# A change to a kernel

A Trainium2 kernel in Tile for eight cores. Each change is traced through the code before it is run; then its result is given, and at the end why.

## The inputs

From the reference program:

~~~python
kernel_name = 'mk_adaln_d1_jaxref_r4_a360af'
~~~

The reference program's inputs, by name, type and shape, before any split over the cores:

~~~text
L0_attn_x: bfloat16 [4, 1024, 512]
L0_attn_w_qkv: bfloat16 [1536, 512]
L0_attn_w_proj: bfloat16 [512, 512]
L0_attn_b_proj: bfloat16 [512]
L0_ffn_gate_w: bfloat16 [8, 512]
L0_ffn_router_bias: bfloat16 [8]
L0_ffn_W1: bfloat16 [8, 512, 352]
L0_ffn_W3: bfloat16 [8, 512, 352]
L0_ffn_W2: bfloat16 [8, 352, 512]
L0_ffn_sw1: bfloat16 [704, 512]
L0_ffn_sw3: bfloat16 [704, 512]
L0_ffn_sw2: bfloat16 [512, 704]
L0_c: bfloat16 [4, 512]
L0_wmod: bfloat16 [512, 3072]
~~~

## The kernel

This version passes the check below.

~~~python
from concourse import mybir
import concourse.bass as bass
from concourse.kernels.custom_comms.operand import get_peer_info
from concourse.libnrt import ArmIdentity, PhysicalAddress, TRN2_NUM_CORES_PER_NODE, logical_to_physical_core_id
ACT = mybir.ActivationFunctionType
ALU = mybir.AluOpType
ET = mybir.EngineType
BF = mybir.dt.bfloat16
F32 = mybir.dt.float32
F32R = mybir.dt.float32r
U32 = mybir.dt.uint32
def input_shard_spec():
    return {
        "L0_attn_x": (("core_a", "core_b"), "hbm", None),
        "L0_c": (("core_a", "core_b"), None),
    }
def bass_arm(k):
    return ArmIdentity(k, n=TRN2_NUM_CORES_PER_NODE)
def root_of(arm):
    return PhysicalAddress.from_phys(logical_to_physical_core_id(arm.logical - arm.logical % 8, arm.node_id_4), node_id=arm.node_id_4)
def kernel(tc, ins, outs):
    nc = tc.nc
    out = outs[0][:, :, :].rearrange("b n c -> (b n) c")
    x_in = ins["L0_attn_x"][0]
    GROUPS = [list(range(8))]
    pid = nc.vector.partition_id()
    pb = nc.vector.snap((pid // 2) * 2, min_val=0, max_val=6)
    with (
        tc.sbuf_pool(name="wp", bufs=1) as wp,
        tc.sbuf_pool(name="act", bufs=1) as ap,
        tc.psum_pool(name="ps", bufs=1) as ps,
        tc.manual_schedule(engines={ET.PE}),
    ):
        def mm(shape=(128, 512), dt=F32):
            return ps.tile(list(shape), dt, name="mm", tag="mm", bufs=4)
        def tp(shape, dt):
            return ps.tile(list(shape), dt, name="tp", tag="tp", bufs=2)
        def sm(shape):
            return ps.tile(list(shape), F32, name="sm", tag="sm", bufs=2)
        x = ap.tile([128, 4, 512], BF, name="x", tag="x")
        nc.sync.dma_start(out=x[:], in_=x_in.rearrange("(t p) c -> p t c", p=128))
        cc = ap.tile([128, 4], BF, name="cc")
        nc.scalar.dma_start(out=cc[:], in_=ins["L0_c"][0].rearrange("(k p) -> p k", p=128), allow_slow_non_contiguous=True)
        wq_n = ap.tile([128, 12, 512], BF, name="wq_n", tag="t24")
        wmod = ap.tile([128, 4, 3072], BF, name="wmod", tag="wmod")
        wpj_n = ap.tile([128, 4, 512], BF, name="wpj_n", tag="wpj_n")
        wq_v = ins["L0_attn_w_qkv"][:, :].rearrange("(o p) c -> p o c", p=128)
        wmod_v = ins["L0_wmod"][:, :].rearrange("(k p) n -> p k n", p=128)
        nc.sync.dma_start(out=wq_n[:, 4:8], in_=wq_v[:, 4:8])
        nc.scalar.dma_start(out=wmod[:, :, 0:1024], in_=wmod_v[:, :, 0:1024])
        nc.sync.dma_start(out=wq_n[:, 8:12], in_=wq_v[:, 8:12])
        nc.scalar.dma_start(out=wq_n[:, 0:4], in_=wq_v[:, 0:4])
        nc.sync.dma_start(out=wpj_n[:], in_=ins["L0_attn_w_proj"][:, :].rearrange("(o p) c -> p o c", p=128))
        bp1 = ap.tile([1, 512], BF, name="bp1")
        nc.scalar.dma_start(out=bp1[:], in_=ins["L0_attn_b_proj"][:].rearrange("(o c) -> o c", o=1))
        nc.sync.dma_start(out=wmod[:, :, 1024:1536], in_=wmod_v[:, :, 1024:1536])
        rbB = ap.tile([128, 8], BF, name="rbB")
        nc.scalar.dma_start(out=rbB[:], in_=ins["L0_ffn_router_bias"][:].partition_broadcast(128))
        gw_n = ap.tile([8, 512], BF, name="gw_n")
        nc.scalar.dma_start(out=gw_n[:], in_=ins["L0_ffn_gate_w"][:, :])
        nc.sync.dma_start(out=wmod[:, :, 1536:3072], in_=wmod_v[:, :, 1536:3072])
        sw2_n = ap.tile([128, 4, 704], BF, name="sw2_n", tag="hs")
        nc.scalar.dma_start(out=sw2_n[:], in_=ins["L0_ffn_sw2"][:, :].rearrange("(o p) c -> p o c", p=128))
        idf = wp.tile([128, 128], F32, name="idf")
        nc.gpsimd.memset(idf[:], 0.0)
        nc.gpsimd.affine_select(out=idf[:], in_=idf[:], compare_op=ALU.not_equal, fill=1.0, base=0,
                                pattern=[[-1, 128]], channel_multiplier=1)
        idb = wp.tile([128, 128], BF, name="idb")
        nc.gpsimd.tensor_copy(idb[:], idf[:])
        iota8 = wp.tile([128, 8], F32, name="iota8")
        nc.gpsimd.iota(iota8[:], pattern=[[1, 8]], base=0, channel_multiplier=0, allow_small_or_imprecise_dtypes=True)
        oneb = wp.tile([128, 128], BF, name="oneb")
        nc.gpsimd.memset(oneb[:], 1.0)
        ltri = wp.tile([128, 128], BF, name="ltri")
        nc.gpsimd.affine_select(out=ltri[:], in_=oneb[:], compare_op=ALU.is_gt, fill=0.0, base=0,
                                pattern=[[1, 128]], channel_multiplier=-1)
        one8 = wp.tile([128, 8], F32, name="one8")
        nc.gpsimd.memset(one8[:], 1.0)
        mhalf = wp.tile([128, 1], F32, name="mhalf")
        nc.gpsimd.memset(mhalf[:], -0.5)
        self_f = ap.tile([48, 4, 4, 32], F32, name="self_f", tag="w2k", bufs=2)
        nc.gpsimd.memset(self_f[:], 0.0)
        for b0 in (0, 32):
            nc.gpsimd.affine_select(out=self_f[:], in_=self_f[:], compare_op=ALU.not_equal, fill=1.0, base=-b0,
                                    pattern=[[-4, 4], [-1, 4], [0, 32]], channel_multiplier=1)
        selr = wp.tile([48, 4, 128], F32R, name="selr")
        nc.vector.tensor_copy(selr[:], self_f[:].rearrange("r c h i -> r c (h i)"))
        warm = ap.tile([128, 1], F32, name="warm")
        nc.scalar.activation(warm[:], mhalf[:], ACT.Silu)
        cs = ap.tile([128, 4], F32, name="cs")
        nc.scalar.activation(cs[:], cc[:], ACT.Silu)
        chl = ap.tile([128, 4, 2], BF, name="chl")
        nc.vector.tensor_copy(chl[:, :, 0], cs[:])
        nc.vector.tensor_tensor(chl[:, :, 1], cs[:], chl[:, :, 0], ALU.subtract)
        crep = ap.tile([128, 4, 2, 128], BF, name="crep", tag="c2k")
        nc.vector.tensor_copy(crep[:], chl[:].unsqueeze(3).to_broadcast([128, 4, 2, 128]))
        def ln_stats(src, name):
            st = ap.tile([128, 4, 6], F32, name=name + "st")
            mv = ap.tile([128, 4, 2], F32, name=name + "mv")
            rs = ap.tile([128, 4], F32, name=name + "rs")
            nm = ap.tile([128, 4], F32, name=name + "nm")
            return st, mv, rs, nm
        def ln_tile(src, dst, bufs, t):
            st, mv, rs, nm = bufs
            nc.vector.bn_stats(st[:, t, :], src)
            nc.vector.bn_aggr(mv[:, t, :], st[:, t, :])
            nc.vector.tensor_scalar_add(mv[:, t, 1:2], mv[:, t, 1:2], 1e-5)
            nc.gpsimd.tensor_tensor(rs[:, t:t + 1], mv[:, t, 1:2], mhalf[:], ALU.pow)
            nc.vector.scalar_tensor_tensor(nm[:, t:t + 1], mv[:, t, 0:1], -1.0, rs[:, t:t + 1], ALU.mult, ALU.mult)
            nc.scalar.activation(dst[:, t, :], src, ACT.Identity, bias=nm[:, t:t + 1], scale=rs[:, t:t + 1])
        z1 = ap.tile([128, 4, 512], F32, name="z1", tag="z")
        b1 = ln_stats(x, "l1")
        st1, mv1, rs1, nm1 = b1
        for t in range(4):
            nc.vector.bn_stats(st1[:, t, :], x[:, t, :])
            nc.vector.bn_aggr(mv1[:, t, :], st1[:, t, :])
        nc.vector.tensor_scalar_add(mv1[:, :, 1], mv1[:, :, 1], 1e-5)
        nc.gpsimd.tensor_tensor(rs1[:], mv1[:, :, 1], mhalf[:].to_broadcast([128, 4]), ALU.pow)
        nc.vector.scalar_tensor_tensor(nm1[:], mv1[:, :, 0], -1.0, rs1[:], ALU.mult, ALU.mult)
        for t in range(4):
            if t % 2:
                nc.vector.tensor_scalar(z1[:, t, :], x[:, t, :], rs1[:, t:t + 1], nm1[:, t:t + 1], ALU.mult, ALU.add)
            else:
                nc.scalar.activation(z1[:, t, :], x[:, t, :], ACT.Identity, bias=nm1[:, t:t + 1], scale=rs1[:, t:t + 1])
        wqT = ap.tile([128, 4, 1536], F32R, name="wqT", tag="wqT")
        flip = [0]
        def evac(dst, src):
            flip[0] ^= 1
            if flip[0]:
                nc.vector.tensor_copy(dst, src)
            else:
                nc.scalar.copy(dst, src)
        def trans_w(nat, nblk, dst, tail=None):
            sizes = [128] * nblk
            if tail:
                sizes[-1] = tail
            for k in range(4):
                for b0 in range(0, nblk, 8):
                    bl = list(range(b0, min(b0 + 8, nblk)))
                    pt = tp([128, 1024], BF)
                    n = 0
                    for b in bl:
                        s = sizes[b]
                        nc.tensor.transpose(pt[:, n:n + s], nat[0:s, b, k * 128:(k + 1) * 128], idb[0:s, 0:s])
                        n += s
                    evac(dst[:, k, b0 * 128:b0 * 128 + n], pt[:, 0:n])
        def trans_q(j):
            for k in range(4):
                pt = tp([128, 512], BF)
                for o in range(4):
                    nc.tensor.transpose(pt[:, o * 128:(o + 1) * 128], wq_n[:, 4 * j + o, k * 128:(k + 1) * 128], idb[:])
                evac(wqT[:, k, j * 512:(j + 1) * 512], pt[:])
        trans_q(1)
        modc = ap.tile([128, 5, 4], F32, name="modc")
        pms = ap.tile([128, 5, 4, 2], F32, name="pms")
        def mods(lo, hi):
            pm = sm([128, 5, 4, 2])
            for i in range(lo, hi):
                j = (0, 1, 3, 4, 5)[i]
                for m in range(4):
                    for k in range(4):
                        nc.tensor.matmul(pm[:, i, m, :], wmod[:, k, j * 512 + m * 128:j * 512 + (m + 1) * 128],
                                         chl[:, k, :], start=k == 0, stop=k == 3)
            nc.vector.tensor_copy(pms[:, lo:hi], pm[:, lo:hi])
            nc.vector.tensor_tensor(modc[:, lo:hi], pms[:, lo:hi, :, 0], pms[:, lo:hi, :, 1], ALU.add)
            for i in (1, 3):
                if lo <= i < hi:
                    nc.vector.tensor_scalar_add(modc[:, i, :], modc[:, i, :], 1.0)
        mods(0, 2)
        hT = ap.tile([128, 4, 512], F32R, name="hT", tag="tC")
        for k in range(4):
            pt = tp([128, 512], F32)
            for t in range(4):
                nc.tensor.transpose(pt[:, t * 128:(t + 1) * 128], z1[:, t, k * 128:(k + 1) * 128], idf[:])
            if k % 2:
                nc.vector.tensor_scalar(hT[:, k, :], pt[:], modc[:, 1, k:k + 1], modc[:, 0, k:k + 1], ALU.mult, ALU.add)
            else:
                nc.scalar.activation(hT[:, k, :], pt[:], ACT.Identity, bias=modc[:, 0, k:k + 1], scale=modc[:, 1, k:k + 1])
        trans_q(2)
        ks = ap.tile([128, 4, 512], F32R, name="ks", tag="tA")
        vs = ap.tile([128, 4, 512], F32R, name="vs", tag="tB")
        for t in range(4):
            pk = mm()
            for k in range(4):
                nc.tensor.matmul(pk[:], hT[:, k, t * 128:(t + 1) * 128], wqT[:, k, 512:1024], start=k == 0, stop=k == 3)
            nc.vector.tensor_relu(ks[:, t, :], pk[:])
            pv = mm()
            for k in range(4):
                nc.tensor.matmul(pv[:], hT[:, k, t * 128:(t + 1) * 128], wqT[:, k, 1024:1536], start=k == 0, stop=k == 3)
            nc.scalar.copy(vs[:, t, :], pv[:])
        onesr = ap.tile([128, 128], F32R, name="onesr")
        nc.vector.tensor_copy(onesr[:], oneb[:])
        pay = ap.tile([128, 4, 34], F32, name="pay")
        pvk = mm()
        pks = sm([128, 4, 2])
        for c in range(4):
            cs_ = slice(c * 128, (c + 1) * 128)
            for t in range(4):
                nc.tensor.matmul(pvk[:, cs_], vs[:, t, cs_], ks[:, t, cs_], start=t == 0, stop=t == 3)
            for t in range(4):
                nc.tensor.matmul(pks[:, c, :], ks[:, t, cs_], onesr[:, 0:2], start=t == 0, stop=t == 3)
        pvk4 = pvk[:].rearrange("p (c q) -> p c q", c=4)
        for h in range(4):
            r = slice(32 * h, 32 * h + 32)
            nc.vector.tensor_copy(pay[r, :, 0:32], pvk4[r, :, r])
        nc.vector.tensor_copy(pay[:, :, 32:34], pks[:])
        every = ap.tile([128, 8, 136], F32, name="every", tag="every")
        with tc.collective(replica_groups=GROUPS, shared_outs=[every[:]], sems=1) as cl:
            (rs_,) = cl.sems
            inc = cl.remote_dma_broadcast_einops(every[:], pay[:].rearrange("p c f -> p (c f)"), remote_sem=rs_, repeat="R p f -> S p R f")
            cl.wait_inc(rs_, inc, acquire=[every[:]])
        trans_q(0)
        qT = ap.tile([128, 4, 512], F32R, name="qT", tag="tD")
        for o in range(4):
            pq = mm()
            for k in range(4):
                nc.tensor.matmul(pq[:], wqT[:, k, o * 128:(o + 1) * 128], hT[:, k, :], start=k == 0, stop=k == 3)
            nc.scalar.activation(qT[:, o, :], pq[:], ACT.Relu)
        wpT = ap.tile([128, 4, 512], F32R, name="wpT", tag="z")
        trans_w(wpj_n, 4, wpT)
        gsB = {}
        for nme, j in (("ga", 2),):
            pg = mm()
            n = 0
            for k in range(4):
                for s in range(2):
                    nc.tensor.matmul(pg[:], crep[:, k, s, :], wmod[:, k, j * 512:(j + 1) * 512], start=n == 0, stop=n == 7)
                    n += 1
            mag = ap.tile([128, 512], F32, name="mag", tag="w2k", bufs=2)
            sg = ap.tile([128, 512], F32, name="sg", tag="w2k", bufs=2)
            gg = wp.tile([128, 512], F32, name=nme)
            nc.vector.tensor_scalar(mag[:], pg[:], -1.0, 0.25, ALU.mult, ALU.max)
            nc.vector.tensor_tensor(mag[:], pg[:], mag[:], ALU.max)
            nc.vector.tensor_scalar(sg[:], pg[:], 0.0, 2.0, ALU.is_ge, ALU.mult)
            nc.vector.scalar_tensor_tensor(gg[:], sg[:], 1.0, mag[:], ALU.subtract, ALU.mult)
            gsB[nme] = gg
        x2 = ap.tile([128, 4, 512], F32, name="x2", tag="tC")
        gab = ap.tile([1, 512], F32R, name="gab", tag="w2k", bufs=2)
        nc.gpsimd.tensor_tensor(gab[:], gsB["ga"][0:1, :], bp1[:], ALU.mult)
        mods(2, 5)
        gbc = wp.tile([128, 4], F32, name="gbc")
        gbt = ap.tile([128, 2, 4], F32, name="gbt")
        nc.vector.tensor_scalar(gbt[:, 0, :], modc[:, 4, :], -1.0, 0.25, ALU.mult, ALU.max)
        nc.vector.tensor_tensor(gbt[:, 0, :], modc[:, 4, :], gbt[:, 0, :], ALU.max)
        nc.vector.tensor_scalar(gbt[:, 1, :], modc[:, 4, :], 0.0, 2.0, ALU.is_ge, ALU.mult)
        nc.vector.scalar_tensor_tensor(gbc[:], gbt[:, 1, :], 1.0, gbt[:, 0, :], ALU.subtract, ALU.mult)
        gT = wp.tile([128, 4, 8], BF, name="gT")
        pgt = tp([128, 32], BF)
        for k in range(4):
            nc.tensor.transpose(pgt[:, k * 8:(k + 1) * 8], gw_n[:, k * 128:(k + 1) * 128], idb[0:8, 0:8])
        nc.vector.tensor_copy(gT[:], pgt[:].rearrange("p (k e) -> p k e", k=4))
        s13 = ap.tile([128, 2, 4, 704], BF, name="s13", tag="s13")
        s1T, s3T = s13[:, 0], s13[:, 1]
        swn = ap.tile([128, 12, 512], BF, name="swn", tag="t24")
        for i, nme in enumerate(("sw1", "sw3")):
            src = ins["L0_ffn_" + nme]
            nc.sync.dma_start(out=swn[:, 6 * i:6 * i + 5, :], in_=src[0:640, :].rearrange("(o p) c -> p o c", p=128))
            nc.sync.dma_start(out=swn[0:64, 6 * i + 5, :], in_=src[640:704, :])
        for o in range(4):
            nc.gpsimd.tensor_scalar(sw2_n[:, o, :], sw2_n[:, o, :], gbc[:, o:o + 1], None, ALU.mult)
        s2T = wp.tile([128, 6, 512], BF, name="s2T")
        def sw_group(g, cp):
            pt = ps.tile([128, 704], BF, name="sm", tag="sm", bufs=2)
            if g < 8:
                for b in range(6):
                    n = 128 if b < 5 else 64
                    nc.tensor.transpose(pt[:, b * 128:b * 128 + n], swn[0:n, 6 * (g // 4) + b, (g % 4) * 128:(g % 4 + 1) * 128], idb[0:n, 0:n])
                cp(s13[:, g // 4, g % 4, :], pt[:])
            else:
                f = g - 8
                w = 128 if f < 5 else 64
                for o in range(4):
                    nc.tensor.transpose(pt[0:w, o * 128:(o + 1) * 128], sw2_n[:, o, f * 128:f * 128 + w], idb[:])
                cp(s2T[0:w, f, :], pt[0:w, 0:512])
        W1f = ap.tile([128, 8 * 1408 + 32], BF, name="W1f", tag="wmod")
        W1 = W1f[:, 0:8 * 1408].rearrange("p (e k h) -> p e k h", e=8, k=4)
        nc.gpsimd.memset(W1f[:, 8 * 1408:], 0.0)
        W3f = wp.tile([128, 8 * 1408 + 32], BF, name="W3f")
        W3 = W3f[:, 0:8 * 1408].rearrange("p (e k h) -> p e k h", e=8, k=4)
        nc.gpsimd.memset(W3f[:, 8 * 1408:], 0.0)
        W2 = ap.tile([128, 8, 3, 512], BF, name="W2", tag="wqT")
        nc.gpsimd.memset(W2[96:128, :, 2, :], 0.0)
        for e in range(8):
            nc.sync.dma_start(out=W1[:, e], in_=ins["L0_ffn_W1"][e].rearrange("(k p) h -> p k h", p=128))
            nc.scalar.dma_start(out=W3[:, e], in_=ins["L0_ffn_W3"][e].rearrange("(k p) h -> p k h", p=128))
            nc.sync.dma_start(out=W2[:, e, 0:2, :], in_=ins["L0_ffn_W2"][e, 0:256, :].rearrange("(k p) h -> p k h", p=128))
            nc.scalar.dma_start(out=W2[0:96, e, 2, :], in_=ins["L0_ffn_W2"][e, 256:352, :])
        BDf = ap.tile([128, 4, 128], F32, name="BDf", tag="w2k", bufs=2)
        nc.gpsimd.memset(BDf[:], 0.0)
        KSf = ap.tile([128, 4, 4], F32, name="KSf")
        nc.gpsimd.memset(KSf[:], 0.0)
        BD = ap.tile([128, 4, 128], F32R, name="BD", tag="c2k")
        KS = ap.tile([128, 4, 4], F32R, name="KS")
        ev = every[:].rearrange("p r (c f) -> p r c f", c=4)
        tot = ap.tile([128, 4, 34], F32, name="tot")
        both = ap.tile([128, 2, 136], F32, name="both")
        nc.vector.tensor_copy(both[:], every[:, bass.ds(pb, 2), :])
        nc.vector.tensor_tensor(tot[:].rearrange("p c f -> p (c f)"), both[:, 0, :], both[:, 1, :], ALU.add)
        for h in range(4):
            r = slice(32 * h, 32 * h + 32)
            nc.vector.tensor_copy(BDf[r, :, r], tot[r, :, 0:32])
            nc.vector.tensor_copy(KSf[r, :, h], tot[r, :, 32])
        nc.vector.tensor_copy(KS[:], KSf[:])
        nc.vector.tensor_copy(BD[:], BDf[:])
        pden = sm([128, 4, 16])
        for t in range(4):
            for c in range(4):
                nc.tensor.matmul(pden[:, t, c * 4:(c + 1) * 4], qT[:, c, t * 128:(t + 1) * 128], KS[:, c, :], start=True, stop=True)
        sw_group(0, nc.scalar.copy)
        rden = ap.tile([128, 4, 16], F32, name="rden")
        nc.vector.tensor_scalar_add(rden[:], pden[:], 1e-15)
        nc.vector.reciprocal(rden[:], rden[:])
        M = ap.tile([128, 4, 512], F32R, name="M", tag="tA")
        for c in range(4):
            pM = mm()
            nc.tensor.matmul(pM[:], BD[:, c, :], wpT[:, c, :], start=True, stop=True)
            nc.vector.tensor_tensor(M[:, c, :], pM[:], gsB["ga"][:], ALU.mult)
        sw_group(1, nc.scalar.copy)
        prd = tp([16, 512], F32)
        for t in range(4):
            nc.tensor.transpose(prd[:, t * 128:(t + 1) * 128], rden[:, t, :], idf[:])
        for g in (2, 3, 4):
            sw_group(g, nc.scalar.copy)
        rdf = ap.tile([16, 512], F32, name="rdf", tag="w2k", bufs=2)
        rdr = ap.tile([48, 512], F32R, name="rdr", tag="rdr")
        nc.vector.memset(rdr[:].bitcast(F32), 0.0)
        nc.vector.tensor_copy(rdf[:], prd[:])
        nc.vector.tensor_copy(rdr[0:16, :], rdf[:])
        nc.vector.tensor_tensor(rdr[32:48, :], rdf[:], rdr[0:16, :], ALU.subtract)
        qn = ap.tile([128, 4, 512], F32R, name="qn", tag="tB")
        for c in range(4):
            pB = mm()
            nc.tensor.matmul(pB[:], selr[:, c, :], rdr[:], start=True, stop=True)
            nc.vector.tensor_tensor(qn[:, c, :], pB[:], qT[:, c, :], ALU.mult)
        for g in (5, 6, 7):
            sw_group(g, nc.scalar.copy)
        z2 = ap.tile([128, 4, 512], F32, name="z2", tag="z")
        b2 = ln_stats(x2, "l2")
        z2b = ap.tile([128, 4, 512], BF, name="z2b", tag="every")
        pas = []
        for t in range(4):
            pa = mm()
            pas.append(pa)
            nc.tensor.matmul(pa[:], idb[:], x[:, t, :], start=True, stop=False)
            nc.tensor.matmul(pa[:], onesr[0:1, :], gab[:], start=False, stop=False)
            for c in range(4):
                nc.tensor.matmul(pa[:], qn[:, c, t * 128:(t + 1) * 128], M[:, c, :], start=False, stop=c == 3)
            ln_tile(pa[:], z2, b2, t)
        hh = ap.tile([128, 4, 512], BF, name="hh")
        hl = ap.tile([128, 4, 512], BF, name="hl", tag="hl")
        for k in range(4):
            pt = tp([128, 512], F32)
            for t in range(4):
                nc.tensor.transpose(pt[:, t * 128:(t + 1) * 128], z2[:, t, k * 128:(k + 1) * 128], idf[:])
            hm = ap.tile([128, 512], F32, name="hm", tag="w2k", bufs=2)
            nc.scalar.activation(hm[:], pt[:], ACT.Identity, bias=modc[:, 2, k:k + 1], scale=modc[:, 3, k:k + 1])
            nc.vector.tensor_copy(hh[:, k, :], hm[:])
            nc.scalar.copy(x2[:, k, :], pas[k][:])
            nc.vector.tensor_tensor(hl[:, k, :], hm[:], hh[:, k, :], ALU.subtract)
        iota_s = ap.tile([128, 1024], mybir.dt.float16, name="iota_s", tag="rdr")
        nc.gpsimd.iota(iota_s[:], pattern=[[1, 1024]], base=0, channel_multiplier=0, allow_small_or_imprecise_dtypes=True)
        plg = sm([128, 4, 8])
        for t in range(4):
            n = 0
            for src in (hh, hl):
                for k in range(4):
                    nc.tensor.matmul(plg[:, t, :], src[:, k, t * 128:(t + 1) * 128], gT[:, k, :], start=n == 0, stop=n == 7)
                    n += 1
        for t in range(4):
            nc.gpsimd.tensor_copy(z2b[:, t, :], z2[:, t, :])
        for g in range(8, 14):
            sw_group(g, nc.scalar.copy)
        sc = ap.tile([128, 4, 8], F32, name="sc")
        nc.scalar.activation(sc[:], plg[:], ACT.Tanh, scale=0.5)
        nc.vector.tensor_scalar(sc[:], sc[:], 0.5, 0.5, ALU.mult, ALU.add)
        sel = ap.tile([128, 4, 8], F32, name="sel")
        nc.vector.tensor_tensor(sel[:], sc[:], rbB[:].unsqueeze(1).to_broadcast([128, 4, 8]), ALU.add)
        mx = ap.tile([128, 4, 8], F32, name="mx")
        mi = ap.tile([128, 4, 8], U32, name="mi")
        for t in range(4):
            nc.vector.max(mx[:, t, :], sel[:, t, :])
            nc.vector.max_index(mi[:, t, :], mx[:, t, :], sel[:, t, :])
        mif = ap.tile([128, 4, 2], F32, name="mif")
        nc.vector.tensor_copy(mif[:], mi[:, :, 0:2])
        io = iota8[:].unsqueeze(1).to_broadcast([128, 4, 8])
        M12 = ap.tile([128, 2, 4, 8], F32, name="M12")
        for j in range(2):
            nc.vector.tensor_tensor(M12[:, j], io, mif[:, :, j:j + 1].to_broadcast([128, 4, 8]), ALU.is_equal)
        maskb = ap.tile([128, 4, 8], BF, name="maskb")
        nc.vector.tensor_tensor(maskb[:], M12[:, 0], M12[:, 1], ALU.add)
        hs = ap.tile([128, 6, 512], BF, name="hs", tag="hs")
        def glu(dst, w, lh1, lh3, eng):
            pa_, pb_ = mm(), mm()
            for k in range(4):
                nc.tensor.matmul(pa_[0:w, :], lh1(k), hh[:, k, :], start=k == 0, stop=k == 3)
            for k in range(4):
                nc.tensor.matmul(pb_[0:w, :], lh3(k), hh[:, k, :], start=k == 0, stop=k == 3)
            sl_ = ap.tile([128, 512], BF, name="sl_", bufs=2)
            nc.scalar.activation(sl_[0:w, :], pa_[0:w, :], ACT.Silu)
            if eng is nc.gpsimd:
                sb_ = ap.tile([128, 512], BF, name="sb_", tag="w2k", bufs=2)
                nc.scalar.copy(sb_[0:w, :], pb_[0:w, :])
                eng.tensor_tensor(dst, sb_[0:w, :], sl_[0:w, :], ALU.mult)
            else:
                eng.tensor_tensor(dst, pb_[0:w, :], sl_[0:w, :], ALU.mult)
        def shared_up(f):
            w = 128 if f < 5 else 64
            glu(hs[0:w, f, :], w, lambda k: s1T[:, k, f * 128:f * 128 + w], lambda k: s3T[:, k, f * 128:f * 128 + w],
                nc.gpsimd if f < 4 else nc.vector)
        shared_up(0)
        prk = sm([128, 5, 8])
        for t in range(4):
            for j in range(t):
                nc.tensor.matmul(prk[:, t, :], oneb[:], maskb[:, j, :], start=j == 0, stop=False)
            nc.tensor.matmul(prk[:, t, :], ltri[:], maskb[:, t, :], start=t == 0, stop=True)
        for t in range(4):
            nc.tensor.matmul(prk[:, 4, :], oneb[:], maskb[:, t, :], start=t == 0, stop=t == 3)
        rk = ap.tile([128, 5, 8], F32, name="rk")
        nc.vector.tensor_copy(rk[:], prk[:])
        cum = ap.tile([128, 8], F32, name="cum")
        nc.vector.tensor_tensor_scan(cum[:], one8[:], rk[:, 4, :], 0.0, ALU.mult, ALU.add)
        nc.vector.tensor_tensor(cum[:], cum[:], rk[:, 4, :], ALU.subtract)
        pe_ = ap.tile([128, 4, 8], F32, name="pe_")
        nc.vector.tensor_tensor(pe_[:], rk[:, 0:4, :], cum[:].unsqueeze(1).to_broadcast([128, 4, 8]), ALU.add)
        t12 = ap.tile([128, 2, 4, 8], F32, name="t12")
        nc.vector.tensor_tensor(t12[:], M12[:], pe_[:].unsqueeze(1).to_broadcast([128, 2, 4, 8]), ALU.mult)
        posf = ap.tile([128, 2, 4], F32, name="posf")
        nc.vector.tensor_reduce(posf[:], t12[:], mybir.AxisListType.X, ALU.add)
        oh = [ap.tile([128, 4, 1024], BF, name=f"oh{j}", tag=("tA", "tB")[j]) for j in range(2)]
        ohs = ap.tile([128, 4, 1024], BF, name="ohs", tag="z")
        with tc.high_priority():
            for t in range(4):
                for j in range(2):
                    nc.vector.tensor_scalar(oh[j][:, t, :], iota_s[:], posf[:, j, t:t + 1], None, ALU.is_equal)
                nc.vector.tensor_tensor(ohs[:, t, :], oh[0][:, t, :], oh[1][:, t, :], ALU.add)
        cnt = ap.tile([1, 2, 8], mybir.dt.int32, name="cnt")
        nc.vector.tensor_scalar_max(cnt[:, 0, :], rk[0:1, 4, :], 1.0)
        nc.vector.tensor_copy(cnt[:, 1, :], cum[0:1, :])
        gt = ap.tile([128, 2, 4], F32, name="gt")
        nc.vector.tensor_tensor(t12[:], M12[:], sc[:].unsqueeze(1).to_broadcast([128, 2, 4, 8]), ALU.mult)
        nc.vector.tensor_reduce(gt[:], t12[:], mybir.AxisListType.X, ALU.add)
        gs = ap.tile([128, 4], F32, name="gs")
        nc.vector.tensor_tensor(gs[:], gt[:, 0, :], gt[:, 1, :], ALU.add)
        nc.vector.tensor_scalar_max(gs[:], gs[:], 1e-12)
        nc.vector.reciprocal(gs[:], gs[:])
        gtb = ap.tile([128, 2, 4], BF, name="gtb")
        nc.vector.tensor_tensor(gtb[:], gt[:], gs[:].unsqueeze(1).to_broadcast([128, 2, 4]), ALU.mult)
        pe_sh = []
        def load_extent(eng, e):
            c = eng.value_load(cnt[0:1, 0, e:e + 1], min_val=1, max_val=512)
            reg = eng.shape_register(e)
            eng.move_shape([reg], [[(1, c)]])
            return reg
        shared_up(1)
        shared_up(2)
        for e in range(4):
            pe_sh.append(load_extent(nc.tensor, e))
        shared_up(3)
        zsc = ap.tile([128, 4, 1536], BF, name="zsc")
        nc.gpsimd.memset(zsc[:, :, 1024:1536], 0.0)
        for hf in range(2):
            pts = [mm() for _ in range(4)]
            for e in range(4 + 2 * hf, 6 + 2 * hf):
                pe_sh.append(load_extent(nc.tensor, e))
            for t in range(4):
                for k in range(4):
                    nc.tensor.matmul(pts[k][:], z2b[:, t, k * 128:(k + 1) * 128],
                                     ohs[:, t, hf * 512:(hf + 1) * 512], start=t == 0, stop=t == 3)
            for k in range(4):
                dst = zsc[:, k, hf * 512:(hf + 1) * 512]
                if k % 2:
                    nc.vector.tensor_scalar(dst, pts[k][:], modc[:, 3, k:k + 1], modc[:, 2, k:k + 1], ALU.mult, ALU.add)
                else:
                    nc.scalar.activation(dst, pts[k][:], ACT.Identity, bias=modc[:, 2, k:k + 1], scale=modc[:, 3, k:k + 1])
        shared_up(4)
        shared_up(5)
        pgs = sm([128, 8])
        for i in range(8):
            n = 0
            for j in range(2):
                for t in range(4):
                    nc.tensor.matmul(pgs[:, i:i + 1], oh[j][:, t, i * 128:(i + 1) * 128], gtb[:, j, t:t + 1], start=n == 0, stop=n == 7)
                    n += 1
        gsl = ap.tile([128, 8], F32, name="gsl")
        nc.vector.tensor_copy(gsl[:], pgs[:])
        ohT = ap.tile([128, 8, 512], BF, name="ohT", tag="tA")
        glt = ap.tile([128, 6, 3, 512], BF, name="glt", tag="t24")
        nc.gpsimd.memset(glt[:], 0.0)
        yE = ap.tile([128, 2, 4, 512], BF, name="yE", tag="tD")
        nc.gpsimd.memset(yE[:], 0.0)
        ysc = ap.tile([128, 4, 1536], BF, name="ysc", tag="s13")
        wins = [ap.tile([128, 4, 512], BF, name="win0", tag="x"), ap.tile([128, 4, 512], BF, name="win1", tag="wpj_n")]
        gst = [nc.gpsimd.value_load(cnt[0:1, 1, e:e + 1], min_val=0, max_val=1024) for e in range(7)]
        with tc.manual_schedule(engines={ET.Activation, ET.DVE}):
            act_sh, dve_sh, dst_ = [], [], []
            for e in range(8):
                dst_.append(nc.vector.value_load(cnt[0:1, 1, e:e + 1], min_val=0, max_val=1024))
                act_sh.append(load_extent(nc.scalar, e))
                dve_sh.append(load_extent(nc.vector, e))
            def window(e):
                nc.vector.tensor_copy(wins[e % 2][:], zsc[:, :, bass.ds(dst_[e], 512)])
            def up(e):
                win = wins[e % 2]
                for f in range(3):
                    w = 128 if f < 2 else 96
                    pa_, pb_ = mm(), mm()
                    for p_, Wf in ((pa_, W1f), (pb_, W3f)):
                        for k in range(4):
                            o = e * 1408 + k * 352 + f * 128
                            nc.tensor.matmul(p_[:].shape_from_register(pe_sh[e]), Wf[:, o:o + 128],
                                             win[:, k, :].shape_from_register(pe_sh[e]), start=k == 0, stop=k == 3)
                    nc.scalar.activation(glt[0:w, e % 2, f, :].shape_from_register(act_sh[e]),
                                         pa_[0:w, :].shape_from_register(act_sh[e]), ACT.Silu)
                    nc.scalar.activation(glt[0:w, 2 + e % 2, f, :].shape_from_register(act_sh[e]),
                                         pb_[0:w, :].shape_from_register(act_sh[e]), ACT.Copy)
                pt = ps.tile([128, 512], BF, name="sm", tag="sm", bufs=2)
                for t in range(4):
                    nc.tensor.transpose(pt[:, t * 128:(t + 1) * 128], ohs[:, t, e * 128:(e + 1) * 128], idb[:])
                nc.scalar.copy(ohT[:, e, :], pt[:])
            def down(e):
                nc.vector.tensor_tensor(glt[:, 4 + e % 2], glt[:, e % 2], glt[:, 2 + e % 2], ALU.mult)
                if e + 2 < 8:
                    window(e + 2)
                for d in range(4):
                    py = tp([128, 512], F32)
                    for f in range(3):
                        nc.tensor.matmul(py[:].shape_from_register(pe_sh[e]), W2[:, e, f, d * 128:(d + 1) * 128],
                                         glt[:, 4 + e % 2, f, :].shape_from_register(pe_sh[e]), start=f == 0, stop=f == 2)
                    if d % 2:
                        nc.scalar.activation(yE[:, e % 2, d, :].shape_from_register(act_sh[e]),
                                             py[:].shape_from_register(act_sh[e]), ACT.Copy, scale=gbc[:, d:d + 1])
                    else:
                        nc.vector.tensor_scalar(yE[:, e % 2, d, :].shape_from_register(dve_sh[e]),
                                                py[:].shape_from_register(dve_sh[e]), gbc[:, d:d + 1], None, ALU.mult)
                if e < 7:
                    nc.gpsimd.tensor_copy(ysc[:, :, bass.ds(gst[e], 512)], yE[:, e % 2])
                else:
                    nc.vector.tensor_copy(ysc[:, :, bass.ds(dst_[e], 512)], yE[:, e % 2])
            window(0)
            window(1)
            up(0)
            for e in range(1, 8):
                up(e)
                down(e - 1)
            down(7)
        yrow = ap.tile([128, 8, 512], BF, name="yrow", tag="tB")
        pys = [mm() for _ in range(4)]
        def shared_down(t, fs=range(6)):
            for f in fs:
                w = 128 if f < 5 else 64
                nc.tensor.matmul(pys[t][:], hs[0:w, f, t * 128:(t + 1) * 128], s2T[0:w, f, :], start=f == 0, stop=False)
        def y_rows(i):
            pt = tp([128, 512], BF)
            for d in range(4):
                nc.tensor.transpose(pt[:, d * 128:(d + 1) * 128], ysc[:, d, i * 128:(i + 1) * 128], idb[:])
            if i % 2:
                nc.vector.tensor_scalar(yrow[:, i, :], pt[:], gsl[:, i:i + 1], None, ALU.mult)
            else:
                nc.scalar.activation(yrow[:, i, :], pt[:], ACT.Copy, scale=gsl[:, i:i + 1])
        shared_down(0)
        y_rows(0)
        y_rows(1)
        shared_down(1, range(0, 3))
        y_rows(2)
        y_rows(3)
        shared_down(1, range(3, 6))
        for i in range(4, 8):
            y_rows(i)
        y = ap.tile([128, 4, 512], BF, name="y", tag="hl")
        ov = out.rearrange("(r t p) c -> t p r c", r=8, t=4)
        fin = [ap.tile([128, 2, 8, 512], BF, name=f"fin{t}", tag=("wmod", "wqT")[t]) for t in range(2)]
        peers = {}
        for k in range(TRN2_NUM_CORES_PER_NODE):
            me = bass_arm(k)
            peers[k] = (me.logical % 8, get_peer_info(me.pa, root_of(me)))
        with tc.collective(replica_groups=GROUPS, shared_outs=[fin[0][:], fin[1][:]], sems=4) as cl:
            for t in range(4):
                if t > 1:
                    shared_down(t)
                for i in range(8):
                    nc.tensor.matmul(pys[t][:], ohT[:, i, t * 128:(t + 1) * 128], yrow[:, i, :], start=False, stop=i == 7)
                nc.vector.tensor_tensor(y[:, t, :], pys[t][:], x2[:, t, :], ALU.add)
            cl.wait_entry_barrier(synchronizes=[fin[0][:], fin[1][:]])
            for arm in tc.SwitchCoreId([ET.Pool, ET.SP, ET.Activation], n=TRN2_NUM_CORES_PER_NODE):
                rank, _ = peers[int(arm)]
                base = arm.logical - rank
                if rank:
                    _, peer = peers[int(arm)]
                    for t in range(4):
                        cl.remote_dma(fin[t // 2][:, t % 2, rank], y[:, t, :], remote_sem=cl.sems[t],
                                      pid=peer.peer_pid, routing_id=peer.peer_routing_id, dma_engine_mask=peer.peer_dma_mask)
                else:
                    tot = sum(i.peer_dma_mask.bit_count() for k, (r, i) in peers.items() if r and bass_arm(k).logical - r == base)
                    for t in range(4):
                        q = (nc.sync, nc.scalar)[t % 2]
                        q.dma_start(out=ov[t][:, 0], in_=y[:, t, :])
                        cl.wait_inc(cl.sems[t], tot, acquire=[fin[t // 2][:, t % 2, 1:8]])
                        q.dma_start(out=ov[t][:, 1:8], in_=fin[t // 2][:, t % 2, 1:8])
~~~

## The check

Each version is built for the chip and then run in the instruction-level simulator with its race detector on. The run must end, and the outputs must be finite and agree with the reference within bounds. A version can fail by a data race, a semaphore race, a deadlock, NaN or inf, wrong values, a read of memory that it has not written, or a refusal by the build. The simulator fills memory that was never written with NaN and refuses most reads of bytes that still belong to an earlier tile. Tile gives a tile its slot at its first write; tiles of one tag take their slots in the order in which the code first writes them, while other ready work may be reordered; a deadlock over slots is found when the kernel is built.

## Change 1, to the kernel above

~~~diff
--- before.py
+++ after.py
@@ -29,7 +29,7 @@
         tc.sbuf_pool(name="wp", bufs=1) as wp,
         tc.sbuf_pool(name="act", bufs=1) as ap,
         tc.psum_pool(name="ps", bufs=1) as ps,
-        tc.manual_schedule(engines={ET.PE}),
+        tc.manual_schedule(engines={ET.PE, ET.Pool}),
     ):
         def mm(shape=(128, 512), dt=F32):
             return ps.tile(list(shape), dt, name="mm", tag="mm", bufs=4)
@@ -52,15 +52,15 @@
         nc.scalar.dma_start(out=wq_n[:, 0:4], in_=wq_v[:, 0:4])
         nc.sync.dma_start(out=wpj_n[:], in_=ins["L0_attn_w_proj"][:, :].rearrange("(o p) c -> p o c", p=128))
         bp1 = ap.tile([1, 512], BF, name="bp1")
-        nc.scalar.dma_start(out=bp1[:], in_=ins["L0_attn_b_proj"][:].rearrange("(o c) -> o c", o=1))
+        nc.sync.dma_start(out=bp1[:], in_=ins["L0_attn_b_proj"][:].rearrange("(o c) -> o c", o=1))
         nc.sync.dma_start(out=wmod[:, :, 1024:1536], in_=wmod_v[:, :, 1024:1536])
         rbB = ap.tile([128, 8], BF, name="rbB")
-        nc.scalar.dma_start(out=rbB[:], in_=ins["L0_ffn_router_bias"][:].partition_broadcast(128))
+        nc.sync.dma_start(out=rbB[:], in_=ins["L0_ffn_router_bias"][:].partition_broadcast(128))
         gw_n = ap.tile([8, 512], BF, name="gw_n")
-        nc.scalar.dma_start(out=gw_n[:], in_=ins["L0_ffn_gate_w"][:, :])
+        nc.sync.dma_start(out=gw_n[:], in_=ins["L0_ffn_gate_w"][:, :])
         nc.sync.dma_start(out=wmod[:, :, 1536:3072], in_=wmod_v[:, :, 1536:3072])
         sw2_n = ap.tile([128, 4, 704], BF, name="sw2_n", tag="hs")
-        nc.scalar.dma_start(out=sw2_n[:], in_=ins["L0_ffn_sw2"][:, :].rearrange("(o p) c -> p o c", p=128))
+        nc.sync.dma_start(out=sw2_n[:], in_=ins["L0_ffn_sw2"][:, :].rearrange("(o p) c -> p o c", p=128))
         idf = wp.tile([128, 128], F32, name="idf")
         nc.gpsimd.memset(idf[:], 0.0)
         nc.gpsimd.affine_select(out=idf[:], in_=idf[:], compare_op=ALU.not_equal, fill=1.0, base=0,
@@ -78,15 +78,9 @@
         nc.gpsimd.memset(one8[:], 1.0)
         mhalf = wp.tile([128, 1], F32, name="mhalf")
         nc.gpsimd.memset(mhalf[:], -0.5)
-        self_f = ap.tile([48, 4, 4, 32], F32, name="self_f", tag="w2k", bufs=2)
-        nc.gpsimd.memset(self_f[:], 0.0)
-        for b0 in (0, 32):
-            nc.gpsimd.affine_select(out=self_f[:], in_=self_f[:], compare_op=ALU.not_equal, fill=1.0, base=-b0,
-                                    pattern=[[-4, 4], [-1, 4], [0, 32]], channel_multiplier=1)
-        selr = wp.tile([48, 4, 128], F32R, name="selr")
-        nc.vector.tensor_copy(selr[:], self_f[:].rearrange("r c h i -> r c (h i)"))
         warm = ap.tile([128, 1], F32, name="warm")
         nc.scalar.activation(warm[:], mhalf[:], ACT.Silu)
+        zsc = ap.tile([128, 4, 1536], BF, name="zsc")
         cs = ap.tile([128, 4], F32, name="cs")
         nc.scalar.activation(cs[:], cc[:], ACT.Silu)
         chl = ap.tile([128, 4, 2], BF, name="chl")
@@ -116,6 +110,14 @@
             nc.vector.bn_aggr(mv1[:, t, :], st1[:, t, :])
         nc.vector.tensor_scalar_add(mv1[:, :, 1], mv1[:, :, 1], 1e-5)
         nc.gpsimd.tensor_tensor(rs1[:], mv1[:, :, 1], mhalf[:].to_broadcast([128, 4]), ALU.pow)
+        self_f = ap.tile([48, 4, 4, 32], F32, name="self_f", tag="w2k", bufs=2)
+        nc.gpsimd.memset(self_f[:], 0.0)
+        for b0 in (0, 32):
+            nc.gpsimd.affine_select(out=self_f[:], in_=self_f[:], compare_op=ALU.not_equal, fill=1.0, base=-b0,
+                                    pattern=[[-4, 4], [-1, 4], [0, 32]], channel_multiplier=1)
+        selr = wp.tile([48, 4, 128], F32R, name="selr")
+        nc.vector.tensor_copy(selr[:], self_f[:].rearrange("r c h i -> r c (h i)"))
+        nc.gpsimd.memset(zsc[:, :, 1024:1536], 0.0)
         nc.vector.scalar_tensor_tensor(nm1[:], mv1[:, :, 0], -1.0, rs1[:], ALU.mult, ALU.mult)
         for t in range(4):
             if t % 2:
@@ -169,7 +171,7 @@
         mods(0, 2)
         hT = ap.tile([128, 4, 512], F32R, name="hT", tag="tC")
         for k in range(4):
-            pt = tp([128, 512], F32)
+            pt = mm()
             for t in range(4):
                 nc.tensor.transpose(pt[:, t * 128:(t + 1) * 128], z1[:, t, k * 128:(k + 1) * 128], idf[:])
             if k % 2:
@@ -209,6 +211,25 @@
             (rs_,) = cl.sems
             inc = cl.remote_dma_broadcast_einops(every[:], pay[:].rearrange("p c f -> p (c f)"), remote_sem=rs_, repeat="R p f -> S p R f")
             cl.wait_inc(rs_, inc, acquire=[every[:]])
+        BDf = ap.tile([128, 4, 128], F32, name="BDf", tag="tA")
+        nc.gpsimd.memset(BDf[:], 0.0)
+        KSf = ap.tile([128, 4, 4], F32, name="KSf")
+        nc.gpsimd.memset(KSf[:], 0.0)
+        pg = mm()
+        n = 0
+        for k in range(4):
+            for s in range(2):
+                nc.tensor.matmul(pg[:], crep[:, k, s, :], wmod[:, k, 1024:1536], start=n == 0, stop=n == 7)
+                n += 1
+        gg = wp.tile([128, 512], F32, name="gg")
+        mag = ap.tile([128, 512], F32, name="mag", tag="w2k", bufs=2)
+        sg = ap.tile([128, 512], F32, name="sg", tag="w2k", bufs=2)
+        nc.scalar.copy(gg[:], pg[:])
+        nc.vector.tensor_scalar(mag[:], gg[:], 0.25, 0.25, ALU.max, ALU.subtract)
+        nc.vector.tensor_scalar(sg[:], gg[:], 0.0, 0.5, ALU.is_ge, ALU.mult)
+        nc.vector.tensor_scalar(gg[:], gg[:], -0.25, None, ALU.min)
+        nc.gpsimd.tensor_tensor(mag[:], mag[:], sg[:], ALU.add)
+        nc.gpsimd.tensor_tensor(gg[:], gg[:], mag[:], ALU.add)
         trans_q(0)
         qT = ap.tile([128, 4, 512], F32R, name="qT", tag="tD")
         for o in range(4):
@@ -218,32 +239,9 @@
             nc.scalar.activation(qT[:, o, :], pq[:], ACT.Relu)
         wpT = ap.tile([128, 4, 512], F32R, name="wpT", tag="z")
         trans_w(wpj_n, 4, wpT)
-        gsB = {}
-        for nme, j in (("ga", 2),):
-            pg = mm()
-            n = 0
-            for k in range(4):
-                for s in range(2):
-                    nc.tensor.matmul(pg[:], crep[:, k, s, :], wmod[:, k, j * 512:(j + 1) * 512], start=n == 0, stop=n == 7)
-                    n += 1
-            mag = ap.tile([128, 512], F32, name="mag", tag="w2k", bufs=2)
-            sg = ap.tile([128, 512], F32, name="sg", tag="w2k", bufs=2)
-            gg = wp.tile([128, 512], F32, name=nme)
-            nc.vector.tensor_scalar(mag[:], pg[:], -1.0, 0.25, ALU.mult, ALU.max)
-            nc.vector.tensor_tensor(mag[:], pg[:], mag[:], ALU.max)
-            nc.vector.tensor_scalar(sg[:], pg[:], 0.0, 2.0, ALU.is_ge, ALU.mult)
-            nc.vector.scalar_tensor_tensor(gg[:], sg[:], 1.0, mag[:], ALU.subtract, ALU.mult)
-            gsB[nme] = gg
         x2 = ap.tile([128, 4, 512], F32, name="x2", tag="tC")
         gab = ap.tile([1, 512], F32R, name="gab", tag="w2k", bufs=2)
-        nc.gpsimd.tensor_tensor(gab[:], gsB["ga"][0:1, :], bp1[:], ALU.mult)
-        mods(2, 5)
-        gbc = wp.tile([128, 4], F32, name="gbc")
-        gbt = ap.tile([128, 2, 4], F32, name="gbt")
-        nc.vector.tensor_scalar(gbt[:, 0, :], modc[:, 4, :], -1.0, 0.25, ALU.mult, ALU.max)
-        nc.vector.tensor_tensor(gbt[:, 0, :], modc[:, 4, :], gbt[:, 0, :], ALU.max)
-        nc.vector.tensor_scalar(gbt[:, 1, :], modc[:, 4, :], 0.0, 2.0, ALU.is_ge, ALU.mult)
-        nc.vector.scalar_tensor_tensor(gbc[:], gbt[:, 1, :], 1.0, gbt[:, 0, :], ALU.subtract, ALU.mult)
+        nc.gpsimd.tensor_tensor(gab[:], gg[0:1, :], bp1[:], ALU.mult)
         gT = wp.tile([128, 4, 8], BF, name="gT")
         pgt = tp([128, 32], BF)
         for k in range(4):
@@ -256,8 +254,6 @@
             src = ins["L0_ffn_" + nme]
             nc.sync.dma_start(out=swn[:, 6 * i:6 * i + 5, :], in_=src[0:640, :].rearrange("(o p) c -> p o c", p=128))
             nc.sync.dma_start(out=swn[0:64, 6 * i + 5, :], in_=src[640:704, :])
-        for o in range(4):
-            nc.gpsimd.tensor_scalar(sw2_n[:, o, :], sw2_n[:, o, :], gbc[:, o:o + 1], None, ALU.mult)
         s2T = wp.tile([128, 6, 512], BF, name="s2T")
         def sw_group(g, cp):
             pt = ps.tile([128, 704], BF, name="sm", tag="sm", bufs=2)
@@ -274,34 +270,31 @@
                 cp(s2T[0:w, f, :], pt[0:w, 0:512])
         W1f = ap.tile([128, 8 * 1408 + 32], BF, name="W1f", tag="wmod")
         W1 = W1f[:, 0:8 * 1408].rearrange("p (e k h) -> p e k h", e=8, k=4)
-        nc.gpsimd.memset(W1f[:, 8 * 1408:], 0.0)
         W3f = wp.tile([128, 8 * 1408 + 32], BF, name="W3f")
         W3 = W3f[:, 0:8 * 1408].rearrange("p (e k h) -> p e k h", e=8, k=4)
-        nc.gpsimd.memset(W3f[:, 8 * 1408:], 0.0)
         W2 = ap.tile([128, 8, 3, 512], BF, name="W2", tag="wqT")
-        nc.gpsimd.memset(W2[96:128, :, 2, :], 0.0)
         for e in range(8):
             nc.sync.dma_start(out=W1[:, e], in_=ins["L0_ffn_W1"][e].rearrange("(k p) h -> p k h", p=128))
-            nc.scalar.dma_start(out=W3[:, e], in_=ins["L0_ffn_W3"][e].rearrange("(k p) h -> p k h", p=128))
+            nc.sync.dma_start(out=W3[:, e], in_=ins["L0_ffn_W3"][e].rearrange("(k p) h -> p k h", p=128))
             nc.sync.dma_start(out=W2[:, e, 0:2, :], in_=ins["L0_ffn_W2"][e, 0:256, :].rearrange("(k p) h -> p k h", p=128))
-            nc.scalar.dma_start(out=W2[0:96, e, 2, :], in_=ins["L0_ffn_W2"][e, 256:352, :])
-        BDf = ap.tile([128, 4, 128], F32, name="BDf", tag="w2k", bufs=2)
-        nc.gpsimd.memset(BDf[:], 0.0)
-        KSf = ap.tile([128, 4, 4], F32, name="KSf")
-        nc.gpsimd.memset(KSf[:], 0.0)
+            nc.sync.dma_start(out=W2[0:96, e, 2, :], in_=ins["L0_ffn_W2"][e, 256:352, :])
+        nc.gpsimd.memset(W1f[:, 8 * 1408:], 0.0)
+        nc.gpsimd.memset(W3f[:, 8 * 1408:], 0.0)
+        nc.gpsimd.memset(W2[96:128, :, 2, :], 0.0)
         BD = ap.tile([128, 4, 128], F32R, name="BD", tag="c2k")
         KS = ap.tile([128, 4, 4], F32R, name="KS")
         ev = every[:].rearrange("p r (c f) -> p r c f", c=4)
         tot = ap.tile([128, 4, 34], F32, name="tot")
         both = ap.tile([128, 2, 136], F32, name="both")
-        nc.vector.tensor_copy(both[:], every[:, bass.ds(pb, 2), :])
-        nc.vector.tensor_tensor(tot[:].rearrange("p c f -> p (c f)"), both[:, 0, :], both[:, 1, :], ALU.add)
-        for h in range(4):
-            r = slice(32 * h, 32 * h + 32)
-            nc.vector.tensor_copy(BDf[r, :, r], tot[r, :, 0:32])
-            nc.vector.tensor_copy(KSf[r, :, h], tot[r, :, 32])
-        nc.vector.tensor_copy(KS[:], KSf[:])
-        nc.vector.tensor_copy(BD[:], BDf[:])
+        with tc.high_priority():
+            nc.vector.tensor_copy(both[:], every[:, bass.ds(pb, 2), :])
+            nc.vector.tensor_tensor(tot[:].rearrange("p c f -> p (c f)"), both[:, 0, :], both[:, 1, :], ALU.add)
+            for h in range(4):
+                r = slice(32 * h, 32 * h + 32)
+                nc.vector.tensor_copy(BDf[r, :, r], tot[r, :, 0:32])
+                nc.vector.tensor_copy(KSf[r, :, h], tot[r, :, 32])
+            nc.vector.tensor_copy(KS[:], KSf[:])
+            nc.vector.tensor_copy(BD[:], BDf[:])
         pden = sm([128, 4, 16])
         for t in range(4):
             for c in range(4):
@@ -314,11 +307,18 @@
         for c in range(4):
             pM = mm()
             nc.tensor.matmul(pM[:], BD[:, c, :], wpT[:, c, :], start=True, stop=True)
-            nc.vector.tensor_tensor(M[:, c, :], pM[:], gsB["ga"][:], ALU.mult)
+            nc.vector.tensor_tensor(M[:, c, :], pM[:], gg[:], ALU.mult)
         sw_group(1, nc.scalar.copy)
         prd = tp([16, 512], F32)
         for t in range(4):
             nc.tensor.transpose(prd[:, t * 128:(t + 1) * 128], rden[:, t, :], idf[:])
+        mods(2, 5)
+        gbc = wp.tile([128, 4], F32, name="gbc")
+        gbt = ap.tile([128, 2, 4], F32, name="gbt")
+        nc.vector.tensor_scalar(gbt[:, 0, :], modc[:, 4, :], -1.0, 0.25, ALU.mult, ALU.max)
+        nc.vector.tensor_tensor(gbt[:, 0, :], modc[:, 4, :], gbt[:, 0, :], ALU.max)
+        nc.vector.tensor_scalar(gbt[:, 1, :], modc[:, 4, :], 0.0, 2.0, ALU.is_ge, ALU.mult)
+        nc.vector.scalar_tensor_tensor(gbc[:], gbt[:, 1, :], 1.0, gbt[:, 0, :], ALU.subtract, ALU.mult)
         for g in (2, 3, 4):
             sw_group(g, nc.scalar.copy)
         rdf = ap.tile([16, 512], F32, name="rdf", tag="w2k", bufs=2)
@@ -346,6 +346,8 @@
             for c in range(4):
                 nc.tensor.matmul(pa[:], qn[:, c, t * 128:(t + 1) * 128], M[:, c, :], start=False, stop=c == 3)
             ln_tile(pa[:], z2, b2, t)
+        for o in range(4):
+            nc.vector.tensor_scalar(sw2_n[:, o, :], sw2_n[:, o, :], gbc[:, o:o + 1], None, ALU.mult)
         hh = ap.tile([128, 4, 512], BF, name="hh")
         hl = ap.tile([128, 4, 512], BF, name="hl", tag="hl")
         for k in range(4):
@@ -355,7 +357,6 @@
             hm = ap.tile([128, 512], F32, name="hm", tag="w2k", bufs=2)
             nc.scalar.activation(hm[:], pt[:], ACT.Identity, bias=modc[:, 2, k:k + 1], scale=modc[:, 3, k:k + 1])
             nc.vector.tensor_copy(hh[:, k, :], hm[:])
-            nc.scalar.copy(x2[:, k, :], pas[k][:])
             nc.vector.tensor_tensor(hl[:, k, :], hm[:], hh[:, k, :], ALU.subtract)
         iota_s = ap.tile([128, 1024], mybir.dt.float16, name="iota_s", tag="rdr")
         nc.gpsimd.iota(iota_s[:], pattern=[[1, 1024]], base=0, channel_multiplier=0, allow_small_or_imprecise_dtypes=True)
@@ -366,6 +367,8 @@
                 for k in range(4):
                     nc.tensor.matmul(plg[:, t, :], src[:, k, t * 128:(t + 1) * 128], gT[:, k, :], start=n == 0, stop=n == 7)
                     n += 1
+        for k in range(4):
+            nc.scalar.copy(x2[:, k, :], pas[k][:])
         for t in range(4):
             nc.gpsimd.tensor_copy(z2b[:, t, :], z2[:, t, :])
         for g in range(8, 14):
@@ -456,8 +459,6 @@
         for e in range(4):
             pe_sh.append(load_extent(nc.tensor, e))
         shared_up(3)
-        zsc = ap.tile([128, 4, 1536], BF, name="zsc")
-        nc.gpsimd.memset(zsc[:, :, 1024:1536], 0.0)
         for hf in range(2):
             pts = [mm() for _ in range(4)]
             for e in range(4 + 2 * hf, 6 + 2 * hf):
@@ -485,9 +486,8 @@
         nc.vector.tensor_copy(gsl[:], pgs[:])
         ohT = ap.tile([128, 8, 512], BF, name="ohT", tag="tA")
         glt = ap.tile([128, 6, 3, 512], BF, name="glt", tag="t24")
-        nc.gpsimd.memset(glt[:], 0.0)
+        nc.vector.memset(glt[96:128, 0:4, 2, :], 0.0)
         yE = ap.tile([128, 2, 4, 512], BF, name="yE", tag="tD")
-        nc.gpsimd.memset(yE[:], 0.0)
         ysc = ap.tile([128, 4, 1536], BF, name="ysc", tag="s13")
         wins = [ap.tile([128, 4, 512], BF, name="win0", tag="x"), ap.tile([128, 4, 512], BF, name="win1", tag="wpj_n")]
         gst = [nc.gpsimd.value_load(cnt[0:1, 1, e:e + 1], min_val=0, max_val=1024) for e in range(7)]
~~~

### Trace

1. The diff in order.
 - Pool joins PE in the manual schedule, so Pool runs in code order.
 - The loads of `bp1`, `rbB`, `gw_n`, `sw2_n`, `W3` and part of `W2` move from scalar to sync.
 - `self_f`/`selr` move after the LN1 pow; `zsc` and its tail memset move to the front.
 - The `hT` transposes take a `mm` bank instead of `tp`.
 - `BDf` (now tag `tA`) and `KSf` move up after the collective.
 - The gate `gg` is recomputed by another formula, before `trans_q(0)`.
 - `mods(2, 5)` with `gbc` moves after `prd`; the `sw2_n` scaling moves after LN2, onto DVE.
 - The tail memsets of `W1f`, `W3f`, `W2` follow their loads.
 - `both`/`tot`/`BD`/`KS` get high priority.
 - The `x2` copies move after `plg`.
 - `memset(glt[:])` becomes `memset(glt[96:128, 0:4, 2, :])` on DVE; `memset(yE[:])` is dropped.

2. Gate arithmetic. The old result is sign(g)·max(|g|, 0.25), with zero counted as positive. The new one is min(g, -0.25) + (max(g, 0.25) - 0.25) + 0.5·(g ≥ 0).
 - g = 1: -0.25 + 0.75 + 0.5 = 1.
 - g = 0.1: -0.25 + 0 + 0.5 = 0.25.
 - g = -1: -1 + 0 + 0.
 - g = -0.1: -0.25.
 All agree. PSUM `pg` is read only by `nc.scalar.copy(gg[:], pg[:])`. The two Pool adds use SBUF tiles, as the Trainium skill's PSUM page requires when it bars GpSimd from PSUM.

3. Does `mods(2, 5)` read `wmod` after `W1f` has taken its slot? Both have tag `wmod` with one buffer, and the `W1` loads now stand in the code before the matmuls. The release of `wmod` depends on all its accessors, including the later matmuls, so the loads wait. The other direction is a possible cycle: Pool in order stops at `memset(W1f[:, 8 * 1408:], 0.0)` until PE passes `mods(2, 5)`. PE needs before that point `KS`/`BD` (from `BDf` and `KSf`, memset earlier on Pool), `rden`, `swn`, and ACT and DVE copies. `swn` is loaded on sync before `W1`, and its slot `t24` needs only `trans_q(0)`. None of these waits on the Pool memset, so no cycle forms.

4. Tag `tA`: `ks`, `BDf`, `M`, `oh0`, `ohT`. `BDf` is written after the `pvk`/`pks` matmuls finish with `ks`. `M` waits for `nc.vector.tensor_copy(BD[:], BDf[:])`, which precedes it. Tag `w2k` with two slots: `self_f`, `mag`, `sg`, `gab`, `rdf`, and so on. `sg` needs `selr` copied; `gab` needs `sg` or `mag` done by the Pool adds before it; `rdf` needs the other of the two done. Each release is upstream of the next write.

5. PSUM. The four `hT` tiles and then `pk`/`pv` rotate through four `mm` banks, each evacuated by ACT or DVE. The four `pas` tiles now live until after `plg`; between them PE uses only `tp` and `sm`, and the next `mm` request is `shared_up(0)`, after the `x2` copies. `pm` for `mods(2, 5)` writes and reads only indices 2 to 4. `gbc` is written before the DVE scaling of `sw2_n`, and groups 8 to 13 transpose it afterwards. These hold.

6. Pool order later: four LN2 pow ops, `iota_s` (needs `rdr` freed by the `pB` matmuls), the `z2b` copies, the GLU products, the `gst` loads, the `ysc` copies. This follows PE's order. The internals of the collective are not printed; its payload chain `pay` does not depend on moved work.

7. `zsc`: columns 1024 to 1535 are memset early, columns 0 to 1023 are written by the two `hf` trips. `window(e)` reads at most start 1024 plus 512, so every byte it reads is written.

8. `glt`, shape [128, 6, 3, 512]. The remaining memset covers partitions 96-127 of plane f = 2 for indices 0 to 3. Does anything else fill the columns past the expert's count? In `up(0)` the write is `glt[0:w, e % 2, f, :].shape_from_register(act_sh[e])`. The register comes from `eng.move_shape([reg], [[(1, c)]])`, with c the count from `cnt[0:1, 0, e]`. With 512 tokens and two picks each, the counts sum to 1024 over eight experts, an average of 128. For c = 128, `up(0)` writes columns 0-127 of indices 0 and 2.

9. The consumer in `down(0)` has no register shape: `nc.vector.tensor_tensor(glt[:, 4 + e % 2], glt[:, e % 2], glt[:, 2 + e % 2], ALU.mult)`. It reads 3 × 512 columns on 128 partitions. For f = 0, columns 128-511 of indices 0 and 2 have no writer in this tile: the ACT writes stop at 128 and the memset touches only f = 2 on the top quadrant. The slot is `t24`, held before by `wq_n` and `swn`, so these bytes still belong to an earlier tile. For these bytes to be covered on every trip, each parity's early counts would have to reach 512. At c = 512 for experts 0 and 1 the reads would be covered, but the average of 128 makes that remote.

10. `yE`: `nc.vector.tensor_scalar(yE[:, e % 2, d, :].shape_from_register(dve_sh[e])` and its ACT twin write c columns. Then `nc.gpsimd.tensor_copy(ysc[:, :, bass.ds(gst[e], 512)], yE[:, e % 2])` reads all 512 of each d. The slot `tD` held `qT`. The same fault occurs a second time, slightly later in `down(0)`.

11. Would the values matter? The `W2` matmul takes only c columns, and the next expert's window overwrites the surplus in `ysc` from its own start; the last expert's surplus lies at 1024 and beyond, which `y_rows` does not read. The final numbers could thus be right, so wrong values are not the forecast. The read itself is what the check refuses.

12. Weighing. The slot, gate and ordering changes close. The uncovered read of `glt` in `down(0)` occurs on every schedule, whatever the order of engines, and comes before the `yE` read. Forecast: a read of bytes that still hold another tile's data. NaN is the lesser alternative.

Verdict before the run: it reads memory that it has not written, or goes out of bounds (chance of passing: 7 in 100).

### Result

The version read memory that it had not written, or went out of bounds.

~~~text
concourse.bass_interp.WorkerFailure: Worker process crashed during simulation: 1 (exit code 1), 2 (exit code 1), 3 (exit code 1), 4 (exit code 1), 5 (exit code 1), 6 (exit code 1), 7 (exit code 1), 8 (exit code 1)
Worker 1 raised RuntimeError: Attempt to read data for sbuf tensor glt_1296 (id: 115) accessed memory that's potentially conflicting with
- swn_504 (line 252, id: 54)
(The other workers' errors are in this exception's `raised`, and on stderr.)
~~~

## Trying a fix

Steps 8 to 10 found this fault: `glt_1296` is the tile read by the product in `down(0)`, and `swn_504` is the earlier holder of slot `t24`. The repair tried here initialises all columns of `glt` planes 0 to 3, and of `yE`, which step 10 names.

~~~diff
--- before.py
+++ after.py
@@ -487,6 +487,7 @@
         ohT = ap.tile([128, 8, 512], BF, name="ohT", tag="tA")
         glt = ap.tile([128, 6, 3, 512], BF, name="glt", tag="t24")
-        nc.vector.memset(glt[96:128, 0:4, 2, :], 0.0)
+        nc.vector.memset(glt[:, 0:4], 0.0)
         yE = ap.tile([128, 2, 4, 512], BF, name="yE", tag="tD")
+        nc.gpsimd.memset(yE[:], 0.0)
         ysc = ap.tile([128, 4, 1536], BF, name="ysc", tag="s13")
         wins = [ap.tile([128, 4, 512], BF, name="win0", tag="x"), ap.tile([128, 4, 512], BF, name="win1", tag="wpj_n")]
~~~

Every byte of `glt` planes 0 to 3 and of `yE` now has a writer before the full-width reads, and planes 4 and 5 are written whole by the product. The memsets wait only for the readers of `swn` and `qT`, all earlier in PE and DVE work, so no slot cycle is expected and no space is added. The remaining risk is a fault later than `down(0)`, such as in the second collective with Pool in code order, which the crash hid; it weighs little. Chance of passing: 88 in 100.

The patched version passed the check.

The run confirms the two memsets together; no run tested the `yE` one alone, and the patched version was not run on a chip. The patch cures the fault: each byte of `glt` planes 0 to 3 and of `yE` now has a writer. It gives up the narrowing of the `glt` memset to one quadrant of f = 2, and the dropping of the `yE` memset; the `glt` memset stays on DVE and still leaves out planes 4 and 5, which the product writes whole. The columns that the memsets add feed no result that is used, so the patch meets the rule of the check rather than altering the outputs. Bounding the full-width multiply and copy by the count is another place to mend, untested.

## Why change 1 failed

The deciding rule comes from the stated check: it refuses most reads of bytes still belonging to an earlier tile, here the full-width multiply's, even though the surplus results are never used. Before the change, `nc.gpsimd.memset(glt[:], 0.0)` and `nc.gpsimd.memset(yE[:], 0.0)` covered the columns past each count.

By the code a chip would get the right result (not run): the `W2` matmuls take only the counted columns, and surplus `yE` columns in `ysc` are overwritten by the next window or lie at 1024 and above, which `y_rows` never reads.

The trace in hindsight. Step 9 decided it, setting the 512-column multiply against the register-shaped ACT writes of step 8. The average of 128 in step 8 is arithmetic (512·2/8); actual counts are not printed, so step 9's "remote" for counts of 512 rests on a guess that the result bears out for early trips. The message closes step 12's alternative of NaN. The second fault, `yE` in step 10, was never reached by the failing run; the patched version has it covered by `nc.gpsimd.memset(yE[:], 0.0)`.

To carry over. When a change narrows or drops a memset on a tile whose producers write a register-held extent, find every consumer without that register shape and check that it reads only bytes some line still writes, even if the surplus results are never used.
